# A change to a kernel

A Trainium2 kernel in raw Bass. Each change is traced through the code before it is run; then its result is given, and at the end why.

## The inputs

The reference program's inputs, by name, type and shape:

~~~text
L0_attn_x: float32 [8, 1024, 128]
L0_attn_qkv_w: float32 [128, 384]
L0_attn_qkv_b: float32 [384]
L0_attn_gate_w: float32 [128, 128]
L0_attn_gate_b: float32 [128]
L0_attn_ln_g: float32 [128]
L0_attn_ln_b: float32 [128]
L0_ffn_router_w: float32 [8, 128]
L0_ffn_router_b: float32 [8]
L0_ffn_temperature: float32 [1]
L0_ffn_wg: float32 [8, 128, 256]
L0_ffn_wp: float32 [8, 128, 256]
L0_ffn_wo: float32 [8, 256, 128]
~~~

## The kernel

This version passes the check below. Parts that the changes do not touch are left out, as marked.

~~~python
from contextlib import ExitStack
import concourse.bass as bass
from concourse import mybir
F32 = mybir.dt.float32
F32R = mybir.dt.float32r
BF16 = mybir.dt.bfloat16
I32 = mybir.dt.int32
U32 = mybir.dt.uint32
ALU = mybir.AluOpType
ACT = mybir.ActivationFunctionType
AX_X = mybir.AxisListType.X
LN_EPS = 1e-5
# ... lines 13 to 17 left out
def sparse_block_kernel(nc, x, qkv_w, qkv_b, gate_w, gate_b, ln_g, ln_b,
                        router_w, router_b, temperature, wg, wp, wo, out):
    P = nc.NUM_PARTITIONS
    B, T, D = x.shape
    E, _, FF = wg.shape
    C = T // P
    NT = B * C
    G = 4
    GW = G * P
    NG = NT // G
    GB = C // G
    D1 = D + 1
    FB = FF // P
    NTOK = NT * P
    K = E - 1
    K2 = 2 * K
    NE = NT + K - 1
    NB = 20
    AHEAD = 3
    PACK = 8
    NPACK = -(-NE // PACK)
    BASE, Z = slice(0, D), slice(D, 2 * D)
# ... lines 40 to 45 stand in the diff
    by_lower = nc.dram_tensor("by_lower", (NE * P, ROW), F32).ap()
    by_upper = nc.dram_tensor("by_upper", (NE * P, ROW_UP), F32).ap()
    with ExitStack() as ctx:
        def sb(name, shape, dt=F32):
            return ctx.enter_context(nc.sbuf_tensor(name, shape, dt))
        def sem(name):
            return ctx.enter_context(nc.semaphore(name))
        def steps(names):
            return [sem(name) for name in names.split()]
        rows = sb("rows", [P, NT, ROW])
        zT = sb("zT", [P, NT, P])
        ident = sb("ident", [P, P])
        ones = sb("ones", [P, P])
        causal = sb("causal", [P, P])
        minus = sb("minus", [P, P])
        blank = sb("blank", [P, ROW])
        w_raw = sb("w_raw", [P, 4 * D])
        w_in = sb("w_in", [P, 4 * D])
        w_sum = sb("w_sum", [P, 4 * D])
        bias_row = sb("bias_row", [P, 4 * D])
        g_col = sb("g_col", [P, 1])
        b_col = sb("b_col", [P, 1])
        b_wide = sb("b_wide", [P, P])
# ... lines 69 to 86 stand in the diff
        m_dif2 = sb("m_dif2", [P, NT])
        var = sb("var", [P, NT])
# ... lines 89 to 91 left out
        sq = sb("sq", [P, 2, NT])
        rs = sb("rs", [P, 2, NT])
        r12 = sb("r12", [P, NT])
        z_off = sb("z_off", [P, NT])
        r1p = sb("r1p", [P, NT])
        base_off = sb("base_off", [P, NT])
        score = sb("score", [P, NT, E])
# ... lines 99 to 139 left out
        with ExitStack() as early:
            def first(name, shape, dt=F32):
                return early.enter_context(nc.sbuf_tensor(name, shape, dt))
            th = first("th", [P, GW])
            kg = first("kg", [P, GW])
            ek = first("ek", [P, GW])
            rk = first("rk", [P, GW])
# ... lines 147 to 153 stand in the diff
            den = first("den", [P, G])
            rden = first("rden", [P, G])
# ... lines 156 to 158 left out
        relu = sb("relu", [P, 2, FF])
        h = sb("h", [P, 2, FF])
# ... lines 161 to 194 stand in the diff
        def col_summed(s):
            return COL_SHIFTED + ROUND * s + 2
# ... lines 197 to 202 left out
        ROUTE_BANK = 2
        COUNT = slice(K * NT, K * NT + K2)
# ... lines 205 to 216 left out
        def load_numbers(engine, ap, top):
            _, numbers = nc.values_load_multi_w_load_instructions(
# ... lines 219 to 221 left out
        block = ctx.enter_context(nc.Block())
        @block.sync
# ... lines 224 to 232 stand in the diff
            sp.dma_start(by_upper.rearrange("(n p) r -> p n r", p=P),
                         blank[:, 0:ROW_UP].unsqueeze(1).to_broadcast([P, NE, ROW_UP])).then_inc(upper_cleared, 16)
            def load_row(n, source, target):
                q = n % NB
# ... lines 237 to 242 stand in the diff
            sp.wait_ge(route_dve, TABLES_STEP)
            for i in range(NE):
                if i % 2 == 0:
                    sp.wait_ge(landed, sp.value_load(need_no[:, i + 1:i + 2], min_val=1, max_val=NE))
                load_row(NE + i, by_upper.rearrange("(t p) r -> t p r", p=P)[i], row[:, (NE + i) % NB, 0:ROW_UP])
        @block.gpsimd
        def _(pool):
            pool.memset(ones[:], 1.0).then_inc(const_ready, 1)
# ... lines 251 to 255 left out
            pool.memset(tile_h[:], float(P)).then_inc(const_ready, 1)
            pool.memset(before_h[:], 1.0).then_inc(const_ready, 1)
            pool.memset(before_class[:], 1.0).then_inc(const_ready, 1)
            def count_up(target, pattern, base, per_partition=0):
                return pool.iota(target, pattern=pattern, base=base, channel_multiplier=per_partition,
                                 allow_small_or_imprecise_dtypes=True).then_inc(const_ready, 1)
            count_up(rank[:], [[-1, E]], E)
            count_up(class_no[:], [[1, K]], 0)
# ... lines 264 to 269 stand in the diff
            pool.affine_select(out=causal[:], in_=causal[:], compare_op=ALU.is_ge, fill=0.0, base=0,
                               pattern=[[1, P]], channel_multiplier=-1).then_inc(const_ready, 1)
            pool.affine_select(out=before_h[:], in_=before_h[:], compare_op=ALU.is_ge, fill=0.0, base=-1,
                               pattern=[[1, P]], channel_multiplier=-1).then_inc(const_ready, 1)
            pool.affine_select(out=before_class[:], in_=before_class[:], compare_op=ALU.is_ge, fill=0.0, base=-1,
                               pattern=[[1, K2]], channel_multiplier=-1).then_inc(const_ready, 1)
            count_up(blank[:, TOKEN:TOKEN + 1].bitcast(U32), [[1, 1]], NOWHERE)
# ... lines 277 to 306 stand in the diff
                                            rows[:, t, :], None).then_inc(scattered, 16)
            pool.wait_ge(upper_cleared, 16)
            for n in range(NE):
                q = n % NB
                pool.wait_ge(y_saved, n // 2 + 1)
                pool.indirect_dma_start(by_upper, bass.IndirectOffsetOnAxis(
# ... lines 313 to 320 left out
            for n in range(NE, 2 * NE):
                q = n % NB
                pool.wait_ge(y_saved, n // 2 + 1)
                pool.indirect_dma_start(out_rows, bass.IndirectOffsetOnAxis(
                    ap=row[:, q, TOKEN:TOKEN + 1].bitcast(U32), axis=0),
                    row[:, q, BASE], None, bounds_check=NTOK - 1, oob_is_err=False).then_inc(row_out[q], 16)
            for n in range(2 * NE - NB, 2 * NE):
                pool.wait_ge(row_out[n % NB], 16 * turn_of(n))
        @block.scalar
        def _(act):
# ... lines 331 to 341 stand in the diff
                act.activation(zT[:, g * G:(g + 1) * G, :], psum[:, turn_bank[g], :].rearrange("p (g t) -> p g t", g=G),
                               ACT.Identity, bias=ones[:, 0:1]).then_inc(zT_act, 1)
            def root(k):
                t0, t1 = BLOCKS[k]
# ... lines 346 to 371 stand in the diff
                    act.wait_ge(kg_done, n)
                act.activation(th[:], psum[:, 0, :], ACT.Tanh, scale=0.5).then_inc(th_done, 1)
            def exp_query(n):
                act.wait_ge(q_ready, n + 1)
                if n > 0:
                    act.wait_ge(qp_done, n)
                act.activation(eq[:], psum[:, bank_q(n), :], ACT.Exp, bias=minus_one[:]).then_inc(eq_done, 1)
            def exp_key(n):
                act.wait_ge(kg_done, n + 1)
                if n > 0:
# ... lines 382 to 393 stand in the diff
                    act.wait_ge(s_ready, states_before(n))
                act.activation(ktok[:], psum[:, 3, :].rearrange("p (g t) -> p g t", g=G), ACT.Copy)\
                   .then_inc(kt_saved, 1)
            def save_state(n, c):
                b, cb = n // GB, G * (n % GB) + c
                if cb == C - 1:
                    return
                act.wait_ge(s_ready, (C - 1) * b + cb + 1)
# ... lines 402 to 415 stand in the diff
            exp_query(0)
            act.wait_ge(scale_ready, len(BLOCKS) + 1)
            act.wait_ge(z_dve, NG - DVE_GROUPS)
# ... lines 419 to 421 left out
            for n in range(NG):
                ahead = n + 1 < NG
# ... lines 424 to 427 left out
                if ahead:
                    exp_key(n + 1)
                save_state(n, 1)
# ... lines 431 to 444 stand in the diff
                    act.wait_ge(gu_ready, 2 * m - 2)
                act.activation(xT_high[:, m % 2], psum[:, 6 + m % 2, 0:2 * P].rearrange("p (k t) -> p k t", k=2),
                               ACT.Copy).then_inc(xT_rounded, 1)
            def save_relu(n):
# ... lines 449 to 452 left out
                act.activation(relu[:, n % 2, :], psum[:, n % 2, 0:FF], ACT.Relu,
                               scale=row[:, n % NB, by:by + 1]).then_inc(relu_done, 1)
# ... lines 455 to 477 left out
        def _(dve):
# ... lines 479 to 483 left out
                def link(ins):
                    step(ins)
                    dve.wait_ge(signal, count[0])
                return count, step, link
            rw_count, rw_put, rw_link = chain_on(rw_step)
            def router_weights():
                dve.wait_ge(rw_loaded, 16 * 3)
                rw_link(dve.tensor_scalar(temp_c[:], temp[:], TEMP_MIN, None, ALU.max))
                rw_link(dve.reciprocal(rtemp[:], temp_c[:]))
                dve.tensor_scalar(rbt[:], rb[:], rtemp[:], None, ALU.mult)
                dve.wait_ge(rw_pe, 1)
# ... lines 495 to 501 stand in the diff
                for t in range(t0, t1):
                    if t % C == 0:
                        dve.wait_ge(x_in[t // C], 16)
                    last = dve.bn_stats(stats[:, t, :], rows[:, t, BASE])
                stat_link(last)
                stat_put(dve.tensor_tensor(m_sum[:, ts, :], stats[:, ts, 1:3], stats[:, ts, 4:6], ALU.add))
# ... lines 508 to 514 left out
                dve.tensor_scalar(va[:, 1, ts], v2[:, ts], LN_EPS, None, ALU.add).then_inc(var_ready, 1)
            def block_scales(k, t0, t1):
                ts = slice(t0, t1)
                dve.wait_ge(sqrt_out, k + 1)
                stat_link(dve.reciprocal(rs[:, :, ts], sq[:, :, ts]))
                stat_link(dve.tensor_tensor(r12[:, ts], rs[:, 0, ts], rs[:, 1, ts], ALU.mult))
                dve.scalar_tensor_tensor(z_off[:, ts], m_sum[:, ts, 0], -0.5, r12[:, ts], ALU.mult, ALU.mult)\
# ... lines 522 to 527 stand in the diff
            def save_zT(g):
# ... lines 529 to 534 stand in the diff
                    last = dve.tensor_scalar(rows[:, t, Z], rows[:, t, BASE], r12[:, t:t + 1], z_off[:, t:t + 1],
                                             ALU.mult, ALU.add)
# ... lines 537 to 543 stand in the diff
            def by_batch(a):
                return a.rearrange("p (b c) e -> p b c e", c=C)
            def over_c(a):
                return a.rearrange("p (b e) -> p b e", e=E).unsqueeze(2).to_broadcast([P, B, C, E])
            def by_b_e(a):
                return a.rearrange("p (b e) -> p b e", e=E)
            def gate_key(n):
                dve.wait_ge(th_done, n + 1)
# ... lines 552 to 569 left out
            def finish(n):
                dve.wait_ge(o_ready, n + 1)
                o = psum[:, 6:8, 0:2 * D1].rearrange("p b (k x) -> p b k x", x=D1)
                dve.tensor_scalar(den[:].rearrange("p (b k) -> p b k", b=2).unsqueeze(3), o[:, :, :, D:D1],
                                  DEN_EPS, None, ALU.add).then_inc(den_step, 1)
# ... lines 575 to 577 left out
                dve.wait_ge(base_done, n + 1)
                for t in range(G):
                    acc = rows[:, n * G + t, BASE]
                    last = dve.scalar_tensor_tensor(acc, o[:, t // 2, t % 2, 0:D], rden[:, t:t + 1], acc,
# ... lines 582 to 590 stand in the diff
                assert chain[0] == SHIFTED
                link(dve.tensor_reduce(by_b_e(v64[:]), by_batch(rA[:]).rearrange("p b c e -> p b e c"), AX_X, ALU.max))
                assert chain[0] == TOKEN_MAX
            def spread_maxima():
                dve.wait_ge(route_act, 1)
                link(dve.tensor_reduce(t64[:], rB[:], AX_X, ALU.add))
# ... lines 597 to 675 left out
            def slots():
                dve.wait_ge(route_pe, PE_SLOTS)
                for a, bank in PLACES:
                    link(dve.tensor_tensor(placed[:, a].rearrange("p k t -> p (k t)"), psum[:, bank, 0:K * NT],
                                           member[:, a].rearrange("p k t -> p (k t)"), ALU.mult))
                assert chain[0] == PLACED_STEP, chain[0] - PLACED_STEP
                link(dve.tensor_reduce(slot[:], placed[:].rearrange("p a k t -> p a t k"), AX_X, ALU.add))
                step(dve.tensor_copy(slot_u[:], slot[:, 0, :]))
# ... lines 684 to 691 stand in the diff
            shift_columns()
# ... lines 693 to 723 left out
            def tables():
# ... lines 725 to 732 left out
                dve.wait_ge(pack_ready, PACK)
                link(dve.tensor_tensor(shifted, entry_cls.rearrange("o a (r k) -> o (a r) k", k=PACK),
                                       powers[:].unsqueeze(1).to_broadcast([1, 2 * NPACK, PACK]), ALU.mult))
                link(dve.tensor_reduce(packed[:], shifted, AX_X, ALU.add))
                step(dve.tensor_copy(packed_no[:], packed[:]))
                dve.tensor_tensor(begun[:, 0], begun[:, 1], class_len[:].unsqueeze(1).to_broadcast([1, NE, K - 1]),
                                  ALU.mult).then_inc(len_used, 1)
                dve.wait_ge(len_used, 1)
# ... lines 741 to 746 stand in the diff
                if n + 1 < NG:
                    gate_key(n + 1)
                    query(n + 1)
# ... lines 750 to 756 stand in the diff
                                  xT_high[:, m % 2].bitcast(F32), ALU.subtract).then_inc(xT_ready, 1)
# ... lines 758 to 785 left out
        def _(pe):
            pe.wait_ge(rw_loaded, 16 * 3)
            pe.wait_ge(const_ready, NCONST)
            pe.transpose(psum[:, 3, 0:E], rw_raw[:], ident[0:E, 0:E]).then_inc(rw_pe, 1)
            pe.wait_ge(rw_step, 3)
            pe.matmul(psum[:, 6, 0:E], minus[:], rw_turned[:], start=True, stop=True).then_inc(rw_pe, 1)
            def turn_z(at):
                g = TURN_ORDER[at]
                if g < DVE_GROUPS:
                    pe.wait_ge(z_act, g + 1)
                else:
                    pe.wait_ge(z_dve, g - DVE_GROUPS + 1)
                if at >= 3:
                    wait_zT(TURN_ORDER[at - 3])
                for t in range(G):
                    last = pe.transpose(psum[:, turn_bank[g], t * P:(t + 1) * P], rows[:, g * G + t, Z], ident[:])
                last.then_inc(zT_ready[g], 1)
            def wait_zT(g):
                if g >= DVE_GROUPS:
# ... lines 805 to 827 stand in the diff
                    if n > 0:
                        pe.wait_ge(th_done, n)
                    pe.matmul(psum[:, 0, :], w_in[:, WG], zt, start=True, stop=True).then_inc(g_ready, 1)
                if what == "k":
                    if n > EARLY + 1:
                        pe.wait_ge(kg_done, n)
                    elif n > 0:
                        pe.wait_ge(qp_done, n)
                    pe.matmul(psum[:, 1, :], w_in[:, WK], zt, start=True, stop=True).then_inc(k_ready, 1)
                if what == "q":
                    if n <= EARLY:
                        pe.wait_ge(kg_done, n + 1)
                    elif n == EARLY + 1:
                        pe.wait_ge(route_dve, SLOTS_STEP + 1)
# ... lines 842 to 854 stand in the diff
                    pe.wait_ge(a_masked, n + 1)
# ... lines 856 to 862 stand in the diff
                if c == G - 1:
                    last.then_inc(o_ready, 1)
            def add_state(n, c):
                b, cb = n // GB, G * (n % GB) + c
                if c == 0:
                    pe.wait_ge(kt_saved, n + 1)
# ... lines 869 to 875 stand in the diff
                pe.transpose(psum[0:NT, ROUTE_BANK, 0:P], v64[:], ident[:]).then_inc(route_pe, 1)
            def route_spread():
                pe.wait_ge(route_dve, DIAG)
                pe.matmul(psum[:, ROUTE_BANK, 0:NT], ones[0:NT, :], diag[:], start=True, stop=True)\
                  .then_inc(route_pe, 1)
            def route_sums(s):
                pe.wait_ge(route_dve, col_summed(s))
                pe.matmul(psum[:, ROUTE_BANK, 0:NT], ones[:], v64[:], start=True, stop=True).then_inc(route_pe, 1)
            def route_counts():
                pe.wait_ge(route_dve, MEMBER_STEP)
                for a in range(2):
                    for k in range(K):
                        at = COUNT.start + a * K + k
                        last = pe.matmul(psum[0:NT, ROUTE_BANK, at:at + 1], member[:, a, k, :], ones_h[:, 0:1],
# ... lines 890 to 894 left out
            def route_places():
                pe.wait_ge(route_dve, CLASS_STEP)
                pe.wait_ge(a_masked, EARLY)
                for a, bank in PLACES:
# ... lines 899 to 902 left out
                    pe.matmul(place.rearrange("p (k t) -> p k t", t=NT), tile_h[:],
                              class_before[:, a * K:(a + 1) * K].unsqueeze(2).to_broadcast([K2, K, NT]),
# ... lines 905 to 912 stand in the diff
            route_spread()
            for n in range(NG):
                ahead = n + 1 < NG
                if ahead:
                    project(n + 1, "g")
                if n == 1:
                    route_sums(2)
                pe.wait_ge(kp_done, n + 1)
# ... lines 921 to 925 left out
                for c in range(G):
                    last = pe.matmul(psum[:, 4, c * P:(c + 1) * P], kp[:, n % 2, c, :], qp[:, n % 2, c, :],
                                     start=True, stop=True)
                last.then_inc(a_ready, 1)
                if n == 0:
# ... lines 931 to 937 stand in the diff
                if n == 2:
# ... lines 939 to 941 left out
                    route_sums(1)
# ... lines 943 to 950 stand in the diff
                out_chunk(n, 0)
# ... lines 952 to 955 left out
            def turn_row(m):
# ... lines 957 to 961 left out
                for k in range(2):
                    last = pe.transpose(psum[:, 6 + m % 2, k * P:(k + 1) * P], row[:, (2 * m + k) % NB, Z], ident[:])
                last.then_inc(row_turned, 1)
            def up(n, number):
# ... lines 966 to 972 stand in the diff
                pe.matmul(psum[:, n % 2, :], x_low, high, start=False, stop=True).then_inc(gu_ready, 1)
            def turn(n):
# ... lines 975 to 977 left out
                for f in range(FB):
                    last = pe.transpose(psum[:, 2 + n % 2, f * P:(f + 1) * P], h[:, n % 2, f * P:(f + 1) * P], ident[:])
                last.then_inc(hT_ready, 1)
            def down(n, number):
                pe.wait_ge(hT_saved, n + 1)
# ... lines 983 to 1001 stand in the diff
                    n = n0 + i
# ... lines 1003 to 1028 left out
~~~

## The check

Each version is built for the chip and then run in the instruction-level simulator with its race detector on. The run must end, and the outputs must be finite and agree with the reference within bounds. A version can fail by a data race, a semaphore race, a deadlock, NaN or inf, wrong values, a read of memory that it has not written, or a refusal by the build. The simulator fills memory that was never written with NaN and refuses most reads of bytes that still belong to an earlier tile.

## Change 1, to the kernel above

~~~diff
--- before.py
+++ after.py
@@ -40,6 +40,9 @@
     GATE_UP, TOKEN, GATE_LOW, SLOT_UP = range(2 * D, 2 * D + 4)
     ROW_UP, ROW = 2 * D + 2, 2 * D + 4
     NOWHERE = 2 * NE * P
+    LV, V1 = E + D1, slice(E, E + D1)
+    HIGH, LOW, DOWN = slice(0, 2 * FF), slice(2 * FF, 4 * FF), slice(4 * FF, 4 * FF + FB * D)
+    W_EXPERT = DOWN.stop
     assert D == P and C == 8 and GB == 2 and FB == 2 and NE % 2 == 0 and NB % 2 == 0 and K * NT <= 512
     x_view = x.rearrange("b (c p) d -> b p c d", p=P)
     out_rows = out.rearrange("b t d -> (b t) d")
@@ -69,18 +72,18 @@
         rw_raw = sb("rw_raw", [E, D])
         rw_turned = sb("rw_turned", [P, E])
         rw_centred = sb("rw_centred", [P, E])
-        rwT = sb("rwT", [P, E])
         rb = sb("rb", [P, E])
         rbt = sb("rbt", [P, E])
         temp = sb("temp", [P, 1])
         temp_c = sb("temp_c", [P, 1])
         rtemp = sb("rtemp", [P, 1])
         minus_one = sb("minus_one", [P, 1])
-        w_high = sb("w_high", [P, E, 2 * FF], F32R)
-        with nc.sbuf_tensor("w_gp", [P, E, 2 * FF], F32) as w_gp:
+        w_lv = sb("w_lv", [P, E + D])
+        with nc.sbuf_tensor("w_split", [P, E, W_EXPERT], F32R) as w_split:
             pass
-        w_low = sb("w_low", [P, E, 2 * FF], F32R)
-        w_o = sb("w_o", [P, E, FB, D])
+        with nc.sbuf_tensor("w_first", [P, E * W_EXPERT - NT * LV], F32), nc.sbuf_tensor("lv", [P, NT, LV], F32) as lv:
+            pass
+        w_expert = sb("w_expert", [P, E, W_EXPERT])
         stats = sb("stats", [P, NT, 6])
         m_sum = sb("m_sum", [P, NT, 2])
         m_dif = sb("m_dif", [P, NT])
@@ -147,7 +150,6 @@
             eq = first("eq", [P, GW])
             kp = first("kp", [P, 2, G, P])
             qp = first("qp", [P, 2, G, P])
-            v1 = first("v1", [P, 2, G, D1])
             ktok = first("ktok", [P, G, P])
             scores = first("scores", [P, 2, G, P])
             state = first("state", [P, C, D1])
@@ -161,34 +163,40 @@
         hT = sb("hT", [P, 2, FB, P])
         psum = ctx.enter_context(nc.psum_tensor("psum", [P, 8, 512], F32))
         x_in = [sem(f"x_in{b}") for b in range(B)]
-        (w_loaded, ew_loaded, const_ready, lower_cleared, upper_cleared, scattered) = steps(
-            "w_loaded ew_loaded const_ready lower_cleared upper_cleared scattered")
+        (v_loaded, w_loaded, const_ready, lower_cleared, upper_cleared, scattered) = steps(
+            "v_loaded w_loaded const_ready lower_cleared upper_cleared scattered")
         (rw_loaded, rw_pe, rw_step, w_scaled, w_summed, w_sum_saved, w_step) = steps(
             "rw_loaded rw_pe rw_step w_scaled w_summed w_sum_saved w_step")
-        (stat_step, var_ready, sqrt_out, scale_ready, z_act, z_dve, zT_act, zT_dve, logit_ready, base_done) = steps(
-            "stat_step var_ready sqrt_out scale_ready z_act z_dve zT_act zT_dve logit_ready base_done")
+        (stat_step, var_ready, sqrt_out, scale_ready, z_act, z_dve, zT_act, zT_dve, base_done) = steps(
+            "stat_step var_ready sqrt_out scale_ready z_act z_dve zT_act zT_dve base_done")
         zT_ready = [sem(f"zT_ready{g}") for g in range(NG)]
+        lv_ready = [sem(f"lv_ready{g}") for g in range(NG)]
+        (v_biased, w_lv_ready, lv_act, lv_dve) = steps("v_biased w_lv_ready lv_act lv_dve")
+        ew_loaded = [sem(f"ew_loaded{e}") for e in range(E)]
         (route_dve, route_act, route_pe) = steps("route_dve route_act route_pe")
-        (g_ready, k_ready, q_ready, v_ready, th_done, kg_done, ek_done, eq_done, kp_done, qp_done, v_saved) = steps(
-            "g_ready k_ready q_ready v_ready th_done kg_done ek_done eq_done kp_done qp_done v_saved")
+        (g_ready, k_ready, q_ready, th_done, kg_done, ek_done, eq_done, kp_done, qp_done) = steps(
+            "g_ready k_ready q_ready th_done kg_done ek_done eq_done kp_done qp_done")
         (a_ready, a_masked, kt_ready, kt_saved, s_ready, s_saved, o_ready, den_step, row_done) = steps(
             "a_ready a_masked kt_ready kt_saved s_ready s_saved o_ready den_step row_done")
-        (w_rounded, w_split, class_counted, len_used, pack_ready) = steps(
-            "w_rounded w_split class_counted len_used pack_ready")
+        (w_rounded, w_divided, class_counted, len_used, pack_ready) = steps(
+            "w_rounded w_divided class_counted len_used pack_ready")
         row_in = [sem(f"row_in{q}") for q in range(NB)]
         row_out = [sem(f"row_out{q}") for q in range(NB)]
         (row_turned, xT_rounded, xT_ready, gu_ready, relu_done, h_done, hT_ready, hT_saved, wo_done,
          y_saved, landed) = steps(
             "row_turned xT_rounded xT_ready gu_ready relu_done h_done hT_ready hT_saved wo_done y_saved landed")
-        WQ, WK, WV, WG = (slice(i * D, (i + 1) * D) for i in range(4))
-        NCONST = 9 + 5 + 6 + 1
+        WQ, WK, WG, WV = (slice(i * D, (i + 1) * D) for i in range(4))
+        REST = slice(0, 3 * D)
+        EARLY = 3
+        NCONST = 10 + 5 + 6 + 1
+        FREED_BY = [((e + 1) * W_EXPERT - E * W_EXPERT + NT * LV - 1) // (G * LV) for e in range(E)]
+        SPLIT_AFTER = {3: 0, 4: 1, 6: 2, 8: 3, 10: 4, 13: 5, 14: 6}
+        assert all(n > FREED_BY[e] for n, e in SPLIT_AFTER.items()) and FREED_BY[E - 1] == NG - 1
         BLOCKS = [(0, 2 * C), (2 * C, 6 * C), (6 * C, NT)]
-        DVE_GROUPS = 11
-        ROOT_AFTER = 5
-        TURN_ORDER = [0, 1, 2, 3, 4, 5, 6, 11, 7, 12, 8, 13, 9, 14, 10, 15]
-        DENSE_AHEAD = {4: 4, 5: 1, 6: 1, 9: 1, 12: 1}
+        DVE_GROUPS = 10
+        TURN_ORDER = [0, 1, 2, 3, 4, 5, 10, 6, 11, 7, 12, 8, 13, 9, 14, 15]
         turn_bank = {g: 4 + at % 3 for at, g in enumerate(TURN_ORDER)}
-        EARLY = 3
+        lv_bank = {g: 2 * (at % 2) for at, g in enumerate(TURN_ORDER)}
         TABLES_AFTER = 6
         SHIFTED, TOKEN_MAX, DIAG, COL_SHIFTED = 4, 5, 9, 10
         ROUND = 6
@@ -224,9 +232,12 @@
         def _(sp):
             for b in range(B):
                 sp.dma_start(rows[:, b * C:(b + 1) * C, BASE], x_view[b]).then_inc(x_in[b], 16)
-            sp.dma_start(w_gp[:, :, 0:FF], wg.rearrange("e d f -> d e f")).then_inc(ew_loaded, 16)
-            sp.dma_start(w_gp[:, :, FF:2 * FF], wp.rearrange("e d f -> d e f")).then_inc(ew_loaded, 16)
-            sp.dma_start(w_o[:, :, :, :], wo.rearrange("e (b p) d -> p e b d", p=P)).then_inc(ew_loaded, 16)
+            def load_expert(e):
+                sp.dma_start(w_expert[:, e, LOW][:, 0:FF], wg[e]).then_inc(ew_loaded[e], 16)
+                sp.dma_start(w_expert[:, e, LOW][:, FF:2 * FF], wp[e]).then_inc(ew_loaded[e], 16)
+                sp.dma_start(w_expert[:, e, DOWN].rearrange("p (b d) -> p b d", b=FB),
+                             wo[e].rearrange("(b p) d -> p b d", p=P)).then_inc(ew_loaded[e], 16)
+            load_expert(0)
             sp.wait_ge(const_ready, NCONST)
             sp.dma_start(by_lower.rearrange("(n p) r -> p n r", p=P),
                          blank[:].unsqueeze(1).to_broadcast([P, NE, ROW])).then_inc(lower_cleared, 16)
@@ -237,6 +248,9 @@
                 if n >= NB:
                     sp.wait_ge(row_out[q], 16 * turn_of(n - NB))
                 sp.dma_start(target, source).then_inc(row_in[q], 16)
+            for e in range(1, E):
+                sp.wait_ge(o_ready, FREED_BY[e] + 1)
+                load_expert(e)
             sp.wait_ge(scattered, 16 * NT)
             for i in range(NE):
                 load_row(i, by_lower.rearrange("(t p) r -> t p r", p=P)[i], row[:, i % NB, :])
@@ -264,6 +278,7 @@
             count_up(tile_no[:], [[1, NE]], 0)
             count_up(rows[:, :, TOKEN].bitcast(U32), [[P, NT]], 0, 1)
             pool.memset(blank[:], 0.0).then_inc(const_ready, 1)
+            pool.memset(lv[:, :, LV - 1], 1.0).then_inc(const_ready, 1)
             pool.wait_ge(const_ready, NCONST - 7)
             pool.affine_select(out=ident[:], in_=ident[:], compare_op=ALU.not_equal, fill=1.0, base=0,
                                pattern=[[-1, P]], channel_multiplier=1).then_inc(const_ready, 1)
@@ -277,30 +292,30 @@
             count_up(blank[:, SLOT_UP:SLOT_UP + 1].bitcast(U32), [[1, 1]], NOWHERE)
             pool.wait_ge(const_ready, NCONST - 1)
             pool.memset(before_class[0:K, K:K2], 0.0).then_inc(const_ready, 1)
-            pool.wait_ge(w_loaded, 16 * 6)
+            pool.wait_ge(v_loaded, 16 * 4)
             pool.wait_ge(const_ready, NCONST)
             pool.tensor_scalar(b_wide[:], ones[:], b_col[:], 1.0 / P, ALU.mult, ALU.mult)
-            pool.tensor_scalar(w_in[:], w_raw[:], g_col[:], None, ALU.mult).then_inc(w_scaled, 1)
-            pool.tensor_scalar(bias_row[:], bias_row[:], 1.0 / P, None, ALU.mult).then_inc(w_step, 1)
+            pool.tensor_scalar(w_in[:, WV], w_raw[:, WV], g_col[:], None, ALU.mult).then_inc(w_scaled, 1)
+            pool.tensor_scalar(bias_row[:, WV], bias_row[:, WV], 1.0 / P, None, ALU.mult).then_inc(w_step, 1)
+            pool.wait_ge(w_scaled, 1)
+            pool.wait_ge(w_step, 1)
+            pool.tensor_tensor(bias_row[:, WV], bias_row[:, WV], w_in[:, WV], ALU.add).then_inc(v_biased, 1)
+            pool.wait_ge(w_loaded, 16 * 4)
+            pool.tensor_scalar(w_in[:, REST], w_raw[:, REST], g_col[:], None, ALU.mult).then_inc(w_scaled, 1)
+            pool.tensor_scalar(bias_row[:, REST], bias_row[:, REST], 1.0 / P, None, ALU.mult).then_inc(w_step, 1)
             pool.wait_ge(w_sum_saved, 1)
-            pool.wait_ge(w_step, 1)
-            pool.tensor_tensor(w_sum[:], w_sum[:], bias_row[:], ALU.add).then_inc(w_step, 1)
             pool.wait_ge(w_step, 2)
-            pool.tensor_tensor(w_in[:], w_in[:], w_sum[:], ALU.add).then_inc(w_step, 1)
+            pool.tensor_tensor(w_sum[:, REST], w_sum[:, REST], bias_row[:, REST], ALU.add).then_inc(w_step, 1)
             pool.wait_ge(w_step, 3)
+            pool.tensor_tensor(w_in[:, REST], w_in[:, REST], w_sum[:, REST], ALU.add).then_inc(w_step, 1)
+            pool.wait_ge(w_step, 4)
             pool.tensor_scalar(w_in[:, WK], w_in[:, WK], 0.5, None, ALU.mult).then_inc(w_step, 1)
             pool.tensor_scalar(w_in[:, WQ], w_in[:, WQ], 1.0 / P, None, ALU.add).then_inc(w_step, 1)
             for k in range(PACK):
                 pool.memset(powers[:, k:k + 1], float(E ** k)).then_inc(pack_ready, 1)
-            pool.wait_ge(ew_loaded, 48)
             pool.wait_ge(lower_cleared, 16)
             pool.wait_ge(route_dve, SLOTS_STEP)
             for n in range(NG):
-                if n < E:
-                    pool.tensor_copy(w_high[:, n, :], w_gp[:, n, :]).then_inc(w_rounded, 1)
-                    pool.wait_ge(w_rounded, n + 1)
-                    pool.tensor_tensor(w_low[:, n, :], w_gp[:, n, :], w_high[:, n, :].bitcast(F32), ALU.subtract)\
-                        .then_inc(w_split, 1)
                 pool.wait_ge(row_done, n + 1)
                 for t in range(n * G, (n + 1) * G):
                     pool.indirect_dma_start(by_lower, bass.IndirectOffsetOnAxis(ap=slot_u[:, t:t + 1], axis=0),
@@ -331,11 +346,13 @@
             act.dma_start(rw_raw[:], router_w).then_inc(rw_loaded, 16)
             act.dma_start(rb[:], router_b.partition_broadcast(P)).then_inc(rw_loaded, 16)
             act.dma_start(temp[:], temperature.partition_broadcast(P)).then_inc(rw_loaded, 16)
-            act.dma_start(g_col[:], ln_g.rearrange("(p a) -> p a", a=1)).then_inc(w_loaded, 16)
-            act.dma_start(b_col[:], ln_b.rearrange("(p a) -> p a", a=1)).then_inc(w_loaded, 16)
-            act.dma_start(w_raw[:, 0:3 * D], qkv_w).then_inc(w_loaded, 16)
+            act.dma_start(g_col[:], ln_g.rearrange("(p a) -> p a", a=1)).then_inc(v_loaded, 16)
+            act.dma_start(b_col[:], ln_b.rearrange("(p a) -> p a", a=1)).then_inc(v_loaded, 16)
+            act.dma_start(w_raw[:, WV], qkv_w[:, 2 * D:3 * D]).then_inc(v_loaded, 16)
+            act.dma_start(bias_row[:, WV], qkv_b[2 * D:3 * D].partition_broadcast(P)).then_inc(v_loaded, 16)
+            act.dma_start(w_raw[:, 0:2 * D], qkv_w[:, 0:2 * D]).then_inc(w_loaded, 16)
             act.dma_start(w_raw[:, WG], gate_w).then_inc(w_loaded, 16)
-            act.dma_start(bias_row[:, 0:3 * D], qkv_b.partition_broadcast(P)).then_inc(w_loaded, 16)
+            act.dma_start(bias_row[:, 0:2 * D], qkv_b[0:2 * D].partition_broadcast(P)).then_inc(w_loaded, 16)
             act.dma_start(bias_row[:, WG], gate_b.partition_broadcast(P)).then_inc(w_loaded, 16)
             def save_zT(g):
                 act.wait_ge(zT_ready[g], 1)
@@ -346,26 +363,47 @@
                 act.wait_ge(var_ready, k + 1)
                 act.activation(sq[:, :, t0:t1], va[:, :, t0:t1], ACT.Sqrt).then_inc(sqrt_out, 1)
             act.wait_ge(const_ready, NCONST)
-            for k, (t0, t1) in enumerate(BLOCKS):
-                if k < 2:
-                    root(k)
-                if t0 // G >= DVE_GROUPS:
-                    break
-                act.wait_ge(scale_ready, k + 1)
-                last_group = min(t1 // G, DVE_GROUPS) - 1
-                for g in range(t0 // G, last_group + 1):
-                    for t in range(g * G, (g + 1) * G):
-                        last = act.activation(rows[:, t, Z], rows[:, t, BASE], ACT.Identity,
-                                              bias=z_off[:, t:t + 1], scale=r12[:, t:t + 1])
-                    last.then_inc(z_act, 1)
-                    if g == ROOT_AFTER:
-                        root(2)
-                    if g > t0 // G:
-                        save_zT(g - 1)
-                save_zT(last_group)
-                if k == 0:
-                    act.wait_ge(w_summed, 1)
-                    act.activation(w_sum[:], psum[:, 2, :], ACT.Copy).then_inc(w_sum_saved, 1)
+            def normalise(g):
+                for t in range(g * G, (g + 1) * G):
+                    last = act.activation(rows[:, t, Z], rows[:, t, BASE], ACT.Identity,
+                                          bias=z_off[:, t:t + 1], scale=r12[:, t:t + 1])
+                last.then_inc(z_act, 1)
+            def save_lv(g):
+                act.wait_ge(lv_ready[g], 1)
+                act.activation(lv[:, g * G:(g + 1) * G, 0:E + D].rearrange("p (b k) x -> p b k x", b=2),
+                               psum[:, lv_bank[g]:lv_bank[g] + 2, 0:2 * (E + D)].rearrange("p b (k x) -> p b k x", k=2),
+                               ACT.Copy).then_inc(lv_act, 1)
+            root(0)
+            act.wait_ge(scale_ready, 1)
+            normalise(0)
+            normalise(1)
+            save_zT(0)
+            normalise(2)
+            save_zT(1)
+            normalise(3)
+            save_zT(2)
+            save_zT(3)
+            act.wait_ge(w_summed, 2)
+            act.activation(w_sum[:, REST], psum[:, 7, REST], ACT.Copy).then_inc(w_sum_saved, 1)
+            root(1)
+            save_lv(0)
+            act.wait_ge(scale_ready, 2)
+            normalise(4)
+            save_lv(1)
+            save_zT(4)
+            normalise(5)
+            save_lv(2)
+            save_zT(5)
+            root(2)
+            normalise(6)
+            save_lv(3)
+            for g in range(7, DVE_GROUPS):
+                normalise(g)
+                save_zT(g - 1)
+                save_lv(g - 3)
+            save_zT(DVE_GROUPS - 1)
+            for g in range(DVE_GROUPS - 3, DVE_GROUPS):
+                save_lv(g)
             def tanh_gate(n):
                 act.wait_ge(g_ready, n + 1)
                 if n > 0:
@@ -382,12 +420,6 @@
                     act.wait_ge(kp_done, n)
                 act.activation(ek[:], kg[:], ACT.Exp)
                 act.activation(rk[:], kg[:], ACT.Relu).then_inc(ek_done, 1)
-            def save_v(n):
-                act.wait_ge(v_ready, n + 1)
-                if n >= 2:
-                    act.wait_ge(o_ready, n - 1)
-                act.activation(v1[:, n % 2, :, 0:D], psum[:, 3, :].rearrange("p (g d) -> p g d", g=G),
-                               ACT.Copy).then_inc(v_saved, 1)
             def save_kt(n):
                 act.wait_ge(kt_ready, n + 1)
                 if n > 0:
@@ -402,14 +434,15 @@
                 if b > 0:
                     act.wait_ge(o_ready, GB * (b - 1) + (1 if cb + 1 < G else 2))
                 act.activation(state[:, cb + 1, :], psum[:, 5, 0:D1], ACT.Copy).then_inc(s_saved, 1)
-            act.activation(v1[:, :, :, D:D1], ones[:, 0:2 * G].rearrange("p (a g x) -> p a g x", a=2, g=G), ACT.Copy)
+            def round_expert(e):
+                act.wait_ge(ew_loaded[e], 48)
+                act.activation(w_split[:, e, HIGH], w_expert[:, e, LOW], ACT.Copy).then_inc(w_rounded, 1)
             def move_base(n):
                 for t in range(n * G, (n + 1) * G):
                     last = act.activation(rows[:, t, BASE], rows[:, t, BASE], ACT.Identity,
                                           bias=base_off[:, t:t + 1], scale=r1p[:, t:t + 1])
                 last.then_inc(base_done, 1)
             tanh_gate(0)
-            save_v(0)
             act.wait_ge(route_dve, SHIFTED)
             act.activation(rB[:], rA[:], ACT.Exp).then_inc(route_act, 1)
             exp_key(0)
@@ -431,14 +464,15 @@
                 if ahead:
                     exp_query(n + 1)
                 save_state(n, 2)
-                if ahead:
-                    save_v(n + 1)
                 save_state(n, 3)
                 if n < EARLY:
                     for g in range(EARLY * n + 1, EARLY * (n + 1) + 1):
                         move_base(g)
                 elif EARLY * EARLY + 1 + n - EARLY < NG:
                     move_base(EARLY * EARLY + 1 + n - EARLY)
+                if n in SPLIT_AFTER:
+                    round_expert(SPLIT_AFTER[n])
+            round_expert(E - 1)
             def round_xT(m):
                 act.wait_ge(row_turned, m + 1)
                 if m >= 2:
@@ -495,7 +529,7 @@
                 rw_link(dve.tensor_copy(rw_turned[:], psum[:, 3, 0:E]))
                 dve.wait_ge(rw_pe, 2)
                 rw_link(dve.tensor_tensor(rw_centred[:], rw_turned[:], psum[:, 6, 0:E], ALU.add))
-                rw_link(dve.tensor_scalar(rwT[:], rw_centred[:], rtemp[:], None, ALU.mult))
+                rw_link(dve.tensor_scalar(w_lv[:, 0:E], rw_centred[:], rtemp[:], None, ALU.mult))
             stat_count, stat_put, stat_link = chain_on(stat_step)
             def block_stats(t0, t1):
                 ts = slice(t0, t1)
@@ -522,6 +556,10 @@
                    .then_inc(scale_ready, 1)
             for k, (t0, t1) in enumerate(BLOCKS):
                 block_stats(t0, t1)
+                if k == 1:
+                    dve.wait_ge(v_biased, 1)
+                    dve.wait_ge(w_summed, 1)
+                    dve.tensor_tensor(w_lv[:, E:E + D], bias_row[:, WV], psum[:, 3, 0:D], ALU.add).then_inc(w_lv_ready, 1)
                 block_scales(k, t0, t1)
                 if k == 0:
                     router_weights()
@@ -529,6 +567,11 @@
                 dve.wait_ge(zT_ready[g], 1)
                 dve.tensor_scalar(zT[:, g * G:(g + 1) * G, :], psum[:, turn_bank[g], :].rearrange("p (g t) -> p g t", g=G),
                                   1.0, None, ALU.add).then_inc(zT_dve, 1)
+            def save_lv(g):
+                dve.wait_ge(lv_ready[g], 1)
+                dve.tensor_copy(lv[:, g * G:(g + 1) * G, 0:E + D].rearrange("p (b k) x -> p b k x", b=2),
+                                psum[:, lv_bank[g]:lv_bank[g] + 2, 0:2 * (E + D)]
+                                .rearrange("p b (k x) -> p b k x", k=2)).then_inc(lv_dve, 1)
             dve.wait_ge(scale_ready, len(BLOCKS))
             for g in range(DVE_GROUPS, NG):
                 for t in range(g * G, (g + 1) * G):
@@ -537,7 +580,13 @@
                 last.then_inc(z_dve, 1)
                 if g > DVE_GROUPS:
                     save_zT(g - 1)
+                if g > DVE_GROUPS + 1:
+                    save_lv(g - 2)
             save_zT(NG - 1)
+            dve.scalar_tensor_tensor(base_off[:], m_sum[:, :, 0], -0.5, rs[:, 0, :], ALU.mult, ALU.mult)
+            dve.tensor_scalar(r1p[:], rs[:, 0, :], 1.0, None, ALU.add).then_inc(scale_ready, 1)
+            save_lv(NG - 2)
+            save_lv(NG - 1)
             chain, step, link = chain_on(route_dve)
             def over_e(a):
                 return a.unsqueeze(2).to_broadcast([P, NT, E])
@@ -582,9 +631,9 @@
                                                     ALU.mult, ALU.add)
                 last.then_inc(row_done, 1)
             def shift_tokens():
-                dve.wait_ge(logit_ready, NG)
-                link(dve.tensor_tensor(score[:], psum[:, 7, :].rearrange("p (t e) -> p t e", e=E), over_e(sq[:, 1, :]),
-                                       ALU.mult))
+                dve.wait_ge(lv_act, DVE_GROUPS)
+                dve.wait_ge(lv_dve, NG - DVE_GROUPS)
+                link(dve.tensor_tensor(score[:], lv[:, :, 0:E], over_e(sq[:, 1, :]), ALU.mult))
                 link(dve.tensor_tensor(rA[:], score[:], rbt[:].unsqueeze(1).to_broadcast([P, NT, E]), ALU.add))
                 link(dve.tensor_reduce(t64[:], rA[:], AX_X, ALU.max))
                 link(dve.tensor_tensor(rA[:], rA[:], over_e(t64[:]), ALU.subtract))
@@ -684,8 +733,6 @@
                 link(dve.tensor_copy(rows[:, :, SLOT_UP].bitcast(U32), slot[:, 1, :]))
                 assert chain[0] == SLOTS_STEP, chain[0] - SLOTS_STEP
                 link(dve.tensor_copy(first_tile[:].rearrange("o a k -> o (a k)"), psum[0:1, ROUTE_BANK, FIRST]))
-            dve.scalar_tensor_tensor(base_off[:], m_sum[:, :, 0], -0.5, rs[:, 0, :], ALU.mult, ALU.mult)
-            dve.tensor_scalar(r1p[:], rs[:, 0, :], 1.0, None, ALU.add).then_inc(scale_ready, 1)
             shift_tokens()
             gate_key(0)
             spread_maxima()
@@ -741,6 +788,10 @@
                 link(dve.tensor_reduce(need[:], begun[:, 0], AX_X, ALU.add))
                 link(dve.tensor_scalar(need_no[:], need[:], next_first[:, 0:1], 1.0, ALU.add, ALU.max))
                 assert chain[0] == TABLES_STEP, chain[0] - TABLES_STEP
+            def divide_expert(e):
+                dve.wait_ge(w_rounded, e + 1)
+                dve.tensor_tensor(w_split[:, e, LOW], w_expert[:, e, LOW], w_expert[:, e, HIGH], ALU.subtract)\
+                   .then_inc(w_divided, 1)
             for n in range(EARLY, NG):
                 finish(n - 1)
                 mask(n)
@@ -750,7 +801,10 @@
                     key(n + 1)
                 if n == TABLES_AFTER:
                     tables()
+                if n in SPLIT_AFTER:
+                    divide_expert(SPLIT_AFTER[n])
             finish(NG - 1)
+            divide_expert(E - 1)
             def rest_xT(m):
                 dve.wait_ge(xT_rounded, m + 1)
                 dve.tensor_tensor(xT_low[:, m % 2], psum[:, 6 + m % 2, 0:2 * P].rearrange("p (k t) -> p k t", k=2),
@@ -805,23 +859,38 @@
                     pe.wait_ge(zT_dve, g - DVE_GROUPS + 1)
                 else:
                     pe.wait_ge(zT_act, g + 1)
-            def logits(g):
+            def wait_lv(g):
+                if g >= DVE_GROUPS:
+                    pe.wait_ge(lv_dve, g - DVE_GROUPS + 1)
+                else:
+                    pe.wait_ge(lv_act, g + 1)
+            def logits_values(at):
+                g = TURN_ORDER[at]
                 wait_zT(g)
-                for t in range(g * G, (g + 1) * G):
-                    last = pe.matmul(psum[:, 7, t * E:(t + 1) * E], zT[:, t, :], rwT[:], start=True, stop=True)
-                last.then_inc(logit_ready, 1)
+                if at >= 2:
+                    wait_lv(TURN_ORDER[at - 2])
+                for t in range(G):
+                    last = pe.matmul(psum[:, lv_bank[g] + t // 2, (t % 2) * (E + D):(t % 2 + 1) * (E + D)],
+                                     zT[:, g * G + t, :], w_lv[:], start=True, stop=True)
+                last.then_inc(lv_ready[g], 1)
             turn_z(0)
+            pe.wait_ge(w_scaled, 1)
+            pe.matmul(psum[:, 3, 0:D], b_wide[:], w_raw[:, WV], start=True, stop=False)
+            pe.matmul(psum[:, 3, 0:D], minus[:], w_in[:, WV], start=False, stop=True).then_inc(w_summed, 1)
             turn_z(1)
-            pe.wait_ge(w_scaled, 1)
-            pe.matmul(psum[:, 2, :], b_wide[:], w_raw[:], start=True, stop=False)
-            pe.matmul(psum[:, 2, :], minus[:], w_in[:], start=False, stop=True).then_inc(w_summed, 1)
+            turn_z(2)
+            pe.wait_ge(w_scaled, 2)
+            pe.matmul(psum[:, 7, REST], b_wide[:], w_raw[:, REST], start=True, stop=False)
+            pe.matmul(psum[:, 7, REST], minus[:], w_in[:, REST], start=False, stop=True).then_inc(w_summed, 1)
+            turn_z(3)
             pe.wait_ge(rw_step, 5)
+            pe.wait_ge(w_lv_ready, 1)
             for at in range(NG):
-                for _ in range(DENSE_AHEAD.get(at + 1, 0)):
-                    pe.matmul(psum[:, 3, :], ident[:], w_raw[:], start=True, stop=True)
-                if 0 < at < NG - 1:
-                    turn_z(at + 1)
-                logits(TURN_ORDER[at])
+                if 4 <= at + 2 < NG:
+                    turn_z(at + 2)
+                logits_values(at)
+            wait_lv(TURN_ORDER[NG - 2])
+            wait_lv(TURN_ORDER[NG - 1])
             def project(n, what):
                 zt = zT[:, n * G:(n + 1) * G, :].rearrange("p g t -> p (g t)")
                 if what == "g":
@@ -842,13 +911,6 @@
                     else:
                         pe.wait_ge(qp_done, n)
                     pe.matmul(psum[:, bank_q(n), :], w_in[:, WQ], zt, start=True, stop=True).then_inc(q_ready, 1)
-                if what == "v":
-                    if n > 0:
-                        pe.wait_ge(kt_saved, n)
-                    for t in range(G):
-                        last = pe.matmul(psum[:, 3, t * D:(t + 1) * D], zT[:, n * G + t, :], w_in[:, WV],
-                                         start=True, stop=True)
-                    last.then_inc(v_ready, 1)
             def out_chunk(n, c):
                 b, cb = n // GB, G * (n % GB) + c
                 if c == 0:
@@ -856,7 +918,7 @@
                     if n > 0:
                         pe.wait_ge(row_done, n)
                 o = psum[:, 6 + c // 2, (c % 2) * D1:(c % 2 + 1) * D1]
-                last = pe.matmul(o, scores[:, n % 2, c, :], v1[:, n % 2, c, :], start=True, stop=(cb == 0))
+                last = pe.matmul(o, scores[:, n % 2, c, :], lv[:, n * G + c, V1], start=True, stop=(cb == 0))
                 if cb > 0:
                     pe.wait_ge(s_saved, (C - 1) * b + cb)
                     last = pe.matmul(o, qp[:, n % 2, c, :], state[:, cb, :], start=False, stop=True)
@@ -869,7 +931,7 @@
                 if cb < C - 1:
                     if b > 0 or cb > 0:
                         pe.wait_ge(s_saved, (C - 1) * b + cb)
-                    pe.matmul(psum[:, 5, 0:D1], ktok[:, c, :], v1[:, n % 2, c, :],
+                    pe.matmul(psum[:, 5, 0:D1], ktok[:, c, :], lv[:, n * G + c, V1],
                               start=(cb == 0), stop=True, skip_group_check=True).then_inc(s_ready, 1)
             def route_maxima():
                 pe.wait_ge(route_dve, TOKEN_MAX)
@@ -905,8 +967,8 @@
                               start=False, stop=True)
                 pe.matmul(psum[:, ROUTE_BANK, FIRST], ones_h[0:K2, :], class_before[:], start=True, stop=True)\
                   .then_inc(route_pe, 1)
-            pe.wait_ge(w_step, 5)
-            for what in "gkv":
+            pe.wait_ge(w_step, 6)
+            for what in "gk":
                 project(0, what)
             route_maxima()
             project(0, "q")
@@ -931,7 +993,8 @@
                     route_sums(0)
                 if ahead:
                     project(n + 1, "k")
-                pe.wait_ge(v_saved, n + 1)
+                if n > 0:
+                    pe.wait_ge(kt_saved, n)
                 for c in range(G):
                     last = pe.transpose(psum[:, 3, c * P:(c + 1) * P], kp[:, n % 2, c, :], ident[:])
                 last.then_inc(kt_ready, 1)
@@ -943,8 +1006,6 @@
                 if ahead:
                     project(n + 1, "q")
                 add_state(n, 1)
-                if ahead:
-                    project(n + 1, "v")
                 add_state(n, 2)
                 if n == 2:
                     route_places()
@@ -966,7 +1027,7 @@
                 pe.wait_ge(xT_ready, n // 2 + 1)
                 if n >= 2:
                     pe.wait_ge(h_done, n - 1)
-                high, low = (w[:, bass.ds(number, 1), :].rearrange("p a f -> p (a f)") for w in (w_high, w_low))
+                high, low = (w[:, bass.ds(number, 1), :].rearrange("p a f -> p (a f)") for w in (w_split[:, :, HIGH], w_split[:, :, LOW]))
                 x_high, x_low = xT_high[:, n // 2 % 2, n % 2, :], xT_low[:, n // 2 % 2, n % 2, :]
                 pe.matmul(psum[:, n % 2, :], x_high, high, start=True, stop=False)
                 pe.matmul(psum[:, n % 2, :], x_high, low, start=False, stop=False)
@@ -983,19 +1044,24 @@
                 m = n // 2
                 if n % 2 == 0 and m >= 2:
                     pe.wait_ge(y_saved, m - 1)
+                w_down = w_expert[:, :, DOWN]
                 for f in range(FB):
-                    weights = w_o[:, bass.ds(number, 1), f, :].rearrange("p a d -> p (a d)")
+                    weights = w_down[:, bass.ds(number, 1), f * D:(f + 1) * D].rearrange("p a d -> p (a d)")
                     last = pe.matmul(psum[:, 4 + m % 2, n % 2 * D:(n % 2 + 1) * D], hT[:, n % 2, f, :], weights,
                                      start=(f == 0), stop=(f == FB - 1))
                 last.then_inc(wo_done, 1)
-            pe.wait_ge(ew_loaded, 48)
-            pe.wait_ge(w_split, E)
+            for e in range(E - 1):
+                pe.wait_ge(ew_loaded[e], 48)
+            pe.wait_ge(w_divided, E - 1)
             pe.wait_ge(route_dve, TABLES_STEP)
             packs = load_numbers(mybir.EngineType.PE, packed_no[:], E ** PACK - 1)
             def expert(a, i):
                 return (packs[a * NPACK + i // PACK] >> (3 * (i % PACK))) & (E - 1)
             for a in range(2):
                 n0, m0 = a * NE, a * NE // 2
+                if a == 1:
+                    pe.wait_ge(ew_loaded[E - 1], 48)
+                    pe.wait_ge(w_divided, E)
                 turn_row(m0)
                 turn_row(m0 + 1)
                 for i in range(-3, NE):
~~~

### Trace

1. The diff in order.
- Constants: LV, V1, HIGH/LOW/DOWN, W_EXPERT.
- SBUF: `rwT` becomes `w_lv`; `w_split` (F32R) and `w_first`+`lv` share the bytes of `w_expert`; `v1` goes.
- Semaphores: v_loaded, v_biased, w_lv_ready, lv_*, w_divided and ew_loaded[e] are added; logit_ready, v_ready and v_saved go. WG and WV swap; NCONST is 22; DVE_GROUPS is 10; TURN_ORDER changes and lv_bank is new.
- SP: expert 0 is loaded early, the others after o_ready.
- Pool: a `lv` ones column, the weight fold split into V and REST, the expert split removed.
- ACT: new load order, a hand-ordered normalise/save_zT/save_lv sequence, round_expert.
- DVE: w_lv columns, save_lv, logits from `lv`, divide_expert.
- PE: value sums in bank 3, REST sums in bank 7, turn_z(2) and turn_z(3) moved up, logits_values in banks 0-3; out_chunk/add_state read `lv`; expert waits.

2. Shapes. D = P = 128, C = 8, FB = 2, so FF = 256. TURN_ORDER has 16 entries, so NG = 16 and NT = 64; the 3-bit packing with `E - 1` as mask gives E = 8. LV = 137, W_EXPERT = 1024 + 256 = 1280. The area is 10240 floats, `lv` is 8768 and `w_first` is 1472. If the scoped allocations reuse the same base, `lv` fills floats 1472 to 10240. Expert 0 is 0 to 1280 and is clear of `lv`, so its early load is harmless.

3. Does an expert load overwrite live `lv`? A group is 4*137 = 548 floats. FREED_BY is: e=0: -193//548 = -1; e=1: 1087//548 = 1; e=2: 4; e=3: 6; e=4: 8; e=5: 11; e=6: 13; e=7: 8767//548 = 15. `sp.wait_ge(o_ready, FREED_BY[e] + 1)` waits for the last touched group's outputs. The build's asserts hold: 3>-1, 4>1, 6>4, 8>6, 10>8, 13>11, 14>13. The Trainium skill's TensorE page says matmuls complete in program order, so an o_ready count covers earlier lv reads on PE. The place of add_state(n, 3) relative to out_chunk(n, 3) is left out. The DVE logits read is followed by a linked wait before any mask, and out_chunk needs `a_masked`, so it is ordered before o_ready.

4. Const counts. One new memset before the first Pool wait makes 15, and NCONST - 7 = 15. Four affine selects and two iotas make 21 = NCONST - 1, and the last memset makes 22. The ones column is E + D = LV - 1, outside save_lv's 0:E+D, and PE waits for NCONST at its start. This closes.

5. Pool fold. v_loaded gets four DMAs, 64; w_loaded gets four, 64. The w_step increments are V bias 1, REST bias 2, w_sum 3, w_in 4, WK 5, WQ 6; PE waits `w_step, 6`. w_scaled goes 1 then 2, and PE waits 1 and then 2. `bias_row[:, WV]` is added only after `w_scaled` 1 and `w_step` 1, and DVE waits `v_biased`. `b_wide` precedes w_scaled on the same Pool queue; the partition ranges are each core's own, and Pool completes per core in order. No failure is shown here.

6. PE start, banks. The router transpose writes bank 3; DVE copies it out as rw_step 3; PE waits `rw_step, 3` and then writes `psum[:, 6, 0:E]`, giving rw_pe 2. DVE next runs `dve.wait_ge(rw_pe, 2)` and reads `psum[:, 6, 0:E]` into `rw_centred`, which is rw_step 4; `w_lv[:, 0:E]` is rw_step 5.
PE then runs turn_z(0) in bank 4, the V sums in bank 3 (safe after rw_step 3), turn_z(1) in bank 5, and turn_z(2) in bank 4 + 2 % 3 = 6. `pe.wait_ge(rw_step, 5)` now stands after turn_z(3). In the old order, turn_z(2) came in the loop at at=1, behind that wait.

7. Is turn_z(2) ordered after the DVE read of bank 6 by some other route? Its own wait is `pe.wait_ge(z_act, g + 1)` with g = 2, so z_act ≥ 3; `at >= 3` is false, so there is no wait_zT.
- z_act 3 comes from ACT normalise(2), after scale_ready ≥ 1, const_ready and save_zT(0). scale_ready 1 is incremented by `z_off` in block_scales(0), which DVE runs before `router_weights()`. save_zT(0) waits only for PE's zT_ready[0].
- The earlier PE wait `w_scaled, 1` comes from Pool after v_loaded and const_ready; Pool has waited for nothing of DVE by then.
- rw_step 3 precedes the read in question, since `rw_centred` itself needs the matmul that follows that wait.
No chain carries rw_step 4 to PE before turn_z(2). Its first transpose writes columns 0:128 of bank 6 and covers columns 0:8, which DVE reads. The Trainium skill's PSUM page says that a TensorE write beside a VectorE read in one bank and quadrant is a collision, with no arbitration. This is an unordered write after read, a data race. In time DVE may well read first, because PE does turn_z(0) and the sums in between, but nothing enforces it.

8. Other early banks. turn_z(3) reuses bank 4 after wait_zT(0). REST sums in bank 7 are read by ACT before w_sum_saved, and w_step 6 guards the later use. Bank 3's value sums are read by DVE before `w_lv_ready`, for which PE waits before logits_values. lv pairs alternate between banks 0-1 and 2-3, with wait_lv two positions back. 2*(E+D) = 272 columns fits 512.

9. Does the ACT/PE/DVE sequence deadlock? ACT save_zT(3) needs turn_z(3), which needs w_scaled 2 and z_act 4, both earlier. root(1) needs var_ready 2, which DVE gives in block_stats(1) before its w_lv wait. save_lv(0) needs w_lv_ready, from v_biased and w_summed 1. At at=2 PE needs normalise(4), which follows save_lv(0); at=0 has already run. At at=4, turn_z(6) is g=10 and needs scale_ready 3 from root(2), after save_lv(2) and save_zT(5); PE did positions 2 and 5 by at=3. At at=6, logits for g=10 wait lv of g=4, saved after save_zT(6), which PE turned at at=5. At at=8, logits for g=11 wait lv of g=10, which DVE saves after normalise(12) and save_zT(11). No cycle appears.

10. Expert waits. round_expert(e) waits ew_loaded[e] 48 and divide_expert(e) waits w_rounded e+1, in order 0 to 6 and then 7. PE waits w_divided E-1 and, for a = 1, E. Whether the first half never picks expert 7 follows from the class ordering: the lower of two experts cannot be E-1. This closes.

11. Weighing. The one fault found is the moved turn_z(2): it writes bank 6 while the DVE read for `rw_centred` has no ordering before it. A detector that works by ordering reports it on every schedule, near the start of the run. The forecast is a data race on PSUM bank 6.

Verdict before the run: it fails with a data race (chance of passing: 7 in 100).

### Result

The version failed with a data race.

~~~text
PsumBankConflict: PSUM bank conflict (core 0): PE WRITE(psum) and the earlier DVE READ(psum) both use PSUM bank 6, partitions 0-31, and nothing orders them: the earlier instruction is DVE instruction #32 and engine PE is only synchronized with DVE instructions through #31.
Prior Instruction I-3342 : DVE TensorTensor wait:S[rw_pe]>=2 out=[dt.float32@rw_centred_set:[[8, 128], [1, 8]]] in=[dt.float32@rw_turned_set:[[8, 128], [1, 8]], dt.float32@psum_set+3072:[[4096, 128], [1, 8]]] op=AluOpType.add  update:S[rw_step]++1
Current Instruction I-4724 :  PE Matmult wait:S[z_act]>=3 out=[dt.float32@psum_set+3072:[[4096, 128], [1, 128]]] in=[dt.float32@ident_set:[[128, 128], [1, 128]], dt.float32@rows_set+2208:[[16640, 128], [1, 128]]] start_tensor_calc=True stop_tensor_calc=True is_transpose=True tile_size=(128, 128) tile_position=(0, 0) 
~~~

## Why change 1 failed

Another version passed the same check. Against the failing version:

~~~diff
--- before.py
+++ after.py
@@ -528,7 +528,7 @@
                 dve.wait_ge(rw_pe, 1)
                 rw_link(dve.tensor_copy(rw_turned[:], psum[:, 3, 0:E]))
                 dve.wait_ge(rw_pe, 2)
-                rw_link(dve.tensor_tensor(rw_centred[:], rw_turned[:], psum[:, 6, 0:E], ALU.add))
+                rw_link(dve.tensor_tensor(rw_centred[:], rw_turned[:], psum[:, 2, 0:E], ALU.add))
                 rw_link(dve.tensor_scalar(w_lv[:, 0:E], rw_centred[:], rtemp[:], None, ALU.mult))
             stat_count, stat_put, stat_link = chain_on(stat_step)
             def block_stats(t0, t1):
@@ -790,7 +790,7 @@
                 assert chain[0] == TABLES_STEP, chain[0] - TABLES_STEP
             def divide_expert(e):
                 dve.wait_ge(w_rounded, e + 1)
-                dve.tensor_tensor(w_split[:, e, LOW], w_expert[:, e, LOW], w_expert[:, e, HIGH], ALU.subtract)\
+                dve.tensor_tensor(w_split[:, e, LOW], w_expert[:, e, LOW], w_split[:, e, HIGH].bitcast(F32), ALU.subtract)\
                    .then_inc(w_divided, 1)
             for n in range(EARLY, NG):
                 finish(n - 1)
@@ -842,7 +842,7 @@
             pe.wait_ge(const_ready, NCONST)
             pe.transpose(psum[:, 3, 0:E], rw_raw[:], ident[0:E, 0:E]).then_inc(rw_pe, 1)
             pe.wait_ge(rw_step, 3)
-            pe.matmul(psum[:, 6, 0:E], minus[:], rw_turned[:], start=True, stop=True).then_inc(rw_pe, 1)
+            pe.matmul(psum[:, 2, 0:E], minus[:], rw_turned[:], start=True, stop=True).then_inc(rw_pe, 1)
             def turn_z(at):
                 g = TURN_ORDER[at]
                 if g < DVE_GROUPS:
~~~

PE writes scratch into bank 6 with `pe.matmul(psum[:, 6, 0:E], minus[:], rw_turned[:], ...)`, raising `rw_pe` to 2. DVE instruction I-3342 waits for that, reads `psum[:, 6, 0:E]` into `rw_centred` and raises `rw_step` to 4. Change 1 puts `turn_z(2)` ahead of `pe.wait_ge(rw_step, 5)`. Its bank is 4 + 2 % 3 = 6, and its own wait is only `z_act` ≥ 3. The last DVE step PE has waited for is `rw_step` 3, the copy before I-3342, hence "only synchronized with DVE instructions through #31". Row offset 2208 = 8 * 260 + 128 is tile 8, the first of group 2.

In the passing kernel `turn_z(2)` ran inside the loop at `at` = 1, behind `pe.wait_ge(rw_step, 5)`.

The repair moves the scratch write and its read to bank 2, hunks 1 and 3. Bank 2 is next written by `logits_values(1)`, behind that wait, so this is a cure. Hunk 2 only names the shared bytes as `w_split` in F32; whether the old operand would have failed was not run.

The rule is in the message and on the PSUM page: a TensorE write and a VectorE read of one bank and quadrant collide, without arbitration. A chip is exposed too, by collision or overwritten sums, if PE arrives early; no chip run shows it.

The trace in hindsight. The forecast was right, and by the right cause. Step 7 decided it: `z_act` ≥ 3 leads back to `scale_ready` 1, which DVE raises before `router_weights()`, so nothing carries `rw_step` 4 to PE. The message repeats the bank, the wait and the DVE read.

Step 10 rested on left-out lines when it said the first half "never picks expert 7". It also passed over the operand `w_expert[:, e, HIGH]` in `divide_expert`, whose bytes are written under the name `w_split`; the passing version changes it. Step 3 left the place of `add_state(n, 3)` open. The result settles only the bank 6 order, since the run stopped there.

To carry over. When a PE instruction is moved ahead of a semaphore wait, list each PSUM bank it writes and check that the last reader of that bank on another engine is still covered by a wait that remains in front of it, scratch uses of the bank included.
